# A change to a kernel

A Trainium2 kernel in Tile for eight cores. Each change is traced through the code before it is run; then its result is given, and at the end why.

## The inputs

From the reference program:

~~~python
kernel_name = 'mk_seq_postln_d1_jaxref_r4_2083a7'
~~~

The reference program's inputs, by name, type and shape, before any split over the cores:

~~~text
L0_attn_x: bfloat16 [8, 1024, 256]
L0_attn_ln_g: bfloat16 [256]
L0_attn_ln_b: bfloat16 [256]
L0_attn_w_qkv: bfloat16 [768, 256]
L0_attn_b_qkv: bfloat16 [768]
L0_attn_w_ent: bfloat16 [1, 256]
L0_attn_b_ent: bfloat16 [1]
L0_attn_w_out: bfloat16 [256, 256]
L0_attn_b_out: bfloat16 [256]
L0_ffn_w_gate: bfloat16 [704, 256]
L0_ffn_w_up: bfloat16 [704, 256]
L0_ffn_w_down: bfloat16 [256, 704]
~~~

## The kernel

This version passes the check below.

~~~python
import contextlib
import concourse.bass as bass
import concourse.tile as tile
from concourse import mybir
A = mybir.AluOpType
AF = mybir.ActivationFunctionType
X = mybir.AxisListType.X
F32 = mybir.dt.float32
F16 = mybir.dt.float16
BF = mybir.dt.bfloat16
U16 = mybir.dt.uint16
PSUM = bass.MemoryType.PSUM
P = 128
NT = 8
H = 256
NH = 16
I = 704
IS = I // 8
G = 4
WSLOT = 4 * IS + 6 * 32
SC = 16384.0
RND = 1.5 * 2.0**32
PB = {"s2": 3, "pv": 1}
def input_shard_spec():
    eight = ("core_a", "core_b", "hbm")
    return {
        "L0_attn_x": (eight, None, None),
        "L0_ffn_w_gate": (eight, None),
        "L0_ffn_w_up": (eight, None),
        "L0_ffn_w_down": (eight, None),
    }
def kernel(tc, ins, outs):
    nc = tc.nc
    V, S, T, Q, D = nc.vector, nc.scalar, nc.tensor, nc.gpsimd, nc.sync
    out = outs[0]
    x_d = ins["L0_attn_x"][0]
    wqkv_d = ins["L0_attn_w_qkv"]
    bqkv_d = ins["L0_attn_b_qkv"]
    world = [list(range(8))]
    with contextlib.ExitStack() as es:
        const = es.enter_context(tc.tile_pool(name="const", bufs=1))
        work = es.enter_context(tc.tile_pool(name="work", bufs=4))
        pw = es.enter_context(tc.tile_pool(name="pw", bufs=20))
        ps = es.enter_context(tc.tile_pool(name="ps", bufs=2, space=PSUM))
        def mm(dtype=F32, tag="s2"):
            if dtype == F32:
                return ps.tile([P, 512], F32, name=tag + "f", tag=tag, bufs=PB[tag])
            return ps.tile([P, 1024], dtype, name=tag + "h", tag=tag, bufs=PB[tag])
        def big():
            return ps.tile([P, 2, 512], F32, name="s1", tag="s1", bufs=2)
        warm = const.tile([P, 512], BF, name="warm")
        V.memset(warm[:], 0.0)
        def dummy(n):
            for _ in range(n):
                pt = mm(tag="s2")
                T.matmul(pt[:], warm[:, 0:128], warm[:], start=True, stop=True, skip_group_check=True)
        dummy(14)
        x_sb = const.tile([P, NT, H], BF, name="x_sb")
        xv = x_d.rearrange("(t p) h -> p t h", p=P)
        wq_sb = const.tile([P, 6, H], BF, name="wq_sb")
        wqv = wqkv_d.rearrange("(t p) h -> p t h", p=P)
        wo_sb = const.tile([P, 2, H], BF, name="wo_sb")
        wraw = const.tile([IS, 2, H], BF, name="wraw")
        draw = const.tile([P, 192], BF, name="draw")
        D.dma_start(out=x_sb[:, 0:2, :], in_=xv[:, 0:2, :])
        S.dma_start(out=wq_sb[:, 0:4, :], in_=wqv[:, 0:4, :])
        D.dma_start(out=x_sb[:, 2:4, :], in_=xv[:, 2:4, :])
        S.dma_start(out=x_sb[:, 4:8, :], in_=xv[:, 4:8, :])
        def colvec(name, src):
            b = const.tile([P, 2], BF, name=name + "_b")
            D.dma_start(out=b[:], in_=src.rearrange("(t p) -> p t", p=P))
            f = const.tile([P, 2], F32, name=name + "_f")
            S.copy(f[:], b[:])
            return f
        g_sb = colvec("lng", ins["L0_attn_ln_g"][:])
        b_sb = colvec("lnb", ins["L0_attn_ln_b"][:])
        bqk_b = const.tile([P, 2, G], BF, name="bqk_b")
        V.memset(bqk_b[:], 0.0)
        for r in range(4):
            for s in range(2):
                src = bqkv_d[256 * s : 256 * s + 256].rearrange("(g r d) -> r d g", g=G, r=4)[r]
                D.dma_start(out=bqk_b[32 * r : 32 * r + 16, s, :], in_=src)
        went = const.tile([P, 2], BF, name="went")
        D.dma_start(out=went[:], in_=ins["L0_attn_w_ent"][0].rearrange("(t p) -> p t", p=P))
        bent = const.tile([1, 1], BF, name="bent")
        D.dma_start(out=bent[:], in_=ins["L0_attn_b_ent"][:].unsqueeze(0))
        bv = const.tile([1, H], BF, name="bv")
        D.dma_start(out=bv[:], in_=bqkv_d[512:768].unsqueeze(0))
        bo = const.tile([1, H], BF, name="bo")
        D.dma_start(out=bo[:], in_=ins["L0_attn_b_out"][:].unsqueeze(0))
        S.dma_start(out=wq_sb[:, 4:6, :], in_=wqv[:, 4:6, :])
        S.dma_start(out=wo_sb[:], in_=ins["L0_attn_w_out"].rearrange("(t p) h -> p t h", p=P))
        for s, nm in enumerate(("L0_ffn_w_gate", "L0_ffn_w_up")):
            D.dma_start(out=wraw[:, s, :], in_=ins[nm][:, :])
        V.memset(draw[96:P, 128:192], 0.0)
        for c in range(4):
            n = min(192, I - 192 * c)
            D.dma_start(out=draw[32 * c : 32 * c + 32, 0:n], in_=ins["L0_ffn_w_down"][:, 192 * c : 192 * c + n])
        ident_h = const.tile([P, P], F16, name="ident_h")
        ident_b = const.tile([P, P], BF, name="ident_b")
        ident_f = const.tile([P, P], F32, name="ident_f")
        Q.memset(ident_f[:], 0.0)
        Q.affine_select(out=ident_f[:], in_=ident_f[:], pattern=[[-1, P]], compare_op=A.not_equal, fill=1.0, base=0, channel_multiplier=1)
        V.tensor_copy(ident_b[:], ident_f[:])
        V.tensor_copy(ident_h[:], ident_f[:])
        mk = const.tile([P, 2 * 16 * 32 + 64], BF, name="mk")
        mkL = mk[:, 0:1024].rearrange("p (k b a c) -> p k b a c", k=2, b=4, a=4)
        mkR = mk[:, 1024:1088].rearrange("p (k c) -> p k c", k=2)
        m = slice(0, 32)
        V.memset(mkL[m], 0.0)
        V.memset(mkL[0:1], 1.0)
        V.memset(mkR[m], -1e30)
        Q.affine_select(out=mkR[m, 0, :], in_=mkR[m, 0, :], pattern=[[1, 32]], compare_op=A.is_ge, fill=0.0, base=0, channel_multiplier=-1)
        Q.affine_select(out=mkR[m, 1, :], in_=mkR[m, 1, :], pattern=[[-1, 32]], compare_op=A.is_ge, fill=0.0, base=31, channel_multiplier=-1)
        Q.affine_select(out=mkL[m, 0], in_=mkL[m, 0], pattern=[[1, 4], [-1, 4], [0, 32]], compare_op=A.is_ge, fill=0.0, base=-1, channel_multiplier=0)
        Q.affine_select(out=mkL[m, 1], in_=mkL[m, 1], pattern=[[-1, 4], [1, 4], [0, 32]], compare_op=A.is_ge, fill=0.0, base=-1, channel_multiplier=0)
        for b in range(4):
            Q.affine_select(out=mkL[m, 0, b, b, :], in_=mkL[m, 0, b, b, :], pattern=[[-1, 32]], compare_op=A.not_equal, fill=1.0, base=-1, channel_multiplier=1)
            Q.affine_select(out=mkL[m, 1, b, b, :], in_=mkL[m, 1, b, b, :], pattern=[[1, 32]], compare_op=A.not_equal, fill=1.0, base=-32, channel_multiplier=1)
        for r in range(1, 4):
            D.dma_start(out=mk[32 * r : 32 * r + 32, :], in_=mk[0:32, :])
        ones = const.tile([1, P], BF, name="ones")
        V.memset(ones[:], 1.0)
        nhalf = const.tile([P, 8], F32, name="nhalf")
        V.memset(nhalf[:], -0.5)
        wT = const.tile([P, 2, 2, 512], F16, name="wT")
        V.memset(wT[:], 0.0)
        v_sb = const.tile([P, NT, NH, 32], F16, name="v_sb")
        Q.memset(v_sb[:], 0.0)
        Q.memset(v_sb[:, :, :, 16:17], 1.0)
        bqk = const.tile([P, 2, G], F32, name="bqk")
        S.copy(bqk[:], bqk_b[:])
        onecol = const.tile([P, 1], F32, name="onecol")
        V.tensor_reduce(onecol[:], ident_f[:].rearrange("p (r j) -> p r j", r=4)[:, :, 16:17], mybir.AxisListType.XY, A.add)
        V.scalar_tensor_tensor(bqk[:, 1, :], onecol[:].to_broadcast([P, G]), 32.0, bqk[:, 1, :], A.mult, A.add)
        def masks(dst, r, kind):
            w = slice(32 * r, 32 * r + 32)
            return [
                (dst[:, 128 * g + 32 * b : 128 * g + 32 * b + 32], mkL[w, kind, b].rearrange("p a c -> p (a c)"), mkR[w, kind, :], False)
                for g in range(G) for b in range(4)
            ]
        PASS1, PASS2, SUMS, PREP, POST = 0.0, 0.1, 0.2, 0.3, 0.6
        LAT = {"PE": 0.2, "ACT": 0.17, "DVE": 0.12, "POOL": 0.12}
        clock = dict.fromkeys(LAT, 0.0)
        slot_free = {"s1": [0.0, 0.0], "s2": [0.0] * PB["s2"]}
        slot_used = {"s1": 0, "s2": 0}
        fired, tasks, now = {}, [], [0.0]
        def op(eng, cost, acq=None, n=1, rel=(), hold=False):
            return ("op", eng, cost, acq, n, rel, hold)
        def wait(name, n=1):
            return ("wait", name, n)
        def fire(name, delay=0.0):
            fired.setdefault(name, []).append(now[0] + delay)
        def spawn(gen, prio):
            task = [gen, now[0], prio, None]
            task[3] = next(gen, None)
            if task[3]:
                tasks.append(task)
        def start_of(task):
            while task[3] and task[3][0] == "wait":
                _, name, n = task[3]
                if len(fired.get(name, ())) < n:
                    return None
                task[1] = max(task[1], *fired[name])
                now[0] = task[1]
                task[3] = next(task[0], None)
            if not task[3]:
                return None
            _, eng, _, acq, n, _, _ = task[3]
            t = max(clock[eng], task[1])
            if acq:
                if slot_used[acq] + n > len(slot_free[acq]):
                    return None
                t = max([t] + slot_free[acq][slot_used[acq] : slot_used[acq] + n])
            return t
        def schedule(until=None):
            while tasks and until not in fired:
                best = None
                for task in list(tasks):
                    t = start_of(task)
                    if t is not None and (best is None or t + task[2] < best[0]):
                        best = (t + task[2], t, task)
                tasks[:] = [task for task in tasks if task[3]]
                if best is None:
                    assert not tasks, [(x[0].__name__, x[3]) for x in tasks]
                    return
                _, t, task = best
                _, eng, cost, acq, n, rel, hold = task[3]
                clock[eng] = t + cost
                now[0] = t + cost + LAT[eng]
                k = ()
                if acq:
                    k = tuple((acq, slot_used[acq] + z) for z in range(n))
                    slot_used[acq] += n
                for tag, z in rel:
                    slot_turn[tag][z] = now[0]
                    while len(slot_free[tag]) - SLOTS[tag] in slot_turn[tag]:
                        slot_free[tag].append(slot_turn[tag].pop(len(slot_free[tag]) - SLOTS[tag]))
                task[1] = t if hold else now[0]
                try:
                    task[3] = task[0].send(k)
                except StopIteration:
                    task[3] = None
                tasks[:] = [x for x in tasks if x[3]]
        SLOTS = {tag: len(v) for tag, v in slot_free.items()}
        slot_turn = {tag: {} for tag in slot_free}
        def stats(src, n):
            mv = work.tile([P, n, 2], F32, name="mv", tag=f"mv{n}", bufs=3)
            for t in range(n):
                st = work.tile([P, 6], F32, name="st", bufs=4)
                V.bn_stats(st[:], src(t))
                V.bn_aggr(mv[:, t, :], st[:])
            return mv
        def rstd_of(mv, n, eps):
            ve = work.tile([P, n], F32, name="ve", tag=f"ve{n}", bufs=3)
            V.tensor_scalar(ve[:], mv[:, :, 1], eps, None, A.add)
            rs = work.tile([P, n], F32, name="rs", tag=f"rs{n}", bufs=3)
            Q.tensor_tensor(rs[:], ve[:], nhalf[:, :n], A.pow)
            return rs
        def rstd_nb(mv, eps):
            ve = work.tile([P, 1], F32, name="vev", bufs=4)
            V.tensor_scalar(ve[:], mv[:, 0, 1:2], eps, None, A.add)
            yield op("POOL", 0.5)
            rs = work.tile([P, 1], F32, name="rsv", bufs=4)
            Q.tensor_tensor(rs[:], ve[:], nhalf[:, 0:1], A.pow)
            yield op("DVE", 0.07)
            nb = work.tile([P, 1], F32, name="nb", bufs=4)
            V.tensor_scalar(nb[:], mv[:, 0, 0:1], rs[:, 0:1], -1.0, A.mult, A.mult)
            return rs, nb
        def quant(dst, src, nb, mul_eng, out_eng, exact_ties=False, floor=1e-12, pfx="x", bufs=2, np_=P):
            n = nb * 16
            b3 = lambda ap: ap.rearrange("p (b e) -> p b e", e=16)
            am = work.tile([P, nb], F32, name="am", tag=pfx + "am", bufs=bufs)[:np_]
            yield op("DVE", 0.2 + n * 0.00104)
            V.tensor_reduce(am, b3(src), X, A.max, apply_absolute_value=True)
            V.tensor_scalar(am, am, SC / 6.0, SC * floor, A.mult, A.max)
            yield op("DVE", 0.07 + nb * 0.0063)
            ri = work.tile([P, nb], F32, name="ri", tag=pfx + "ri", bufs=bufs)[:np_]
            V.reciprocal(ri, am)
            v = work.tile([P, n], F16, name="v", tag=pfx + "v", bufs=bufs)[:np_]
            yield mul_op(mul_eng, n)
            mul_eng.tensor_tensor(b3(v), b3(src), ri.unsqueeze(2).to_broadcast([np_, nb, 16]), A.mult)
            u = v.bitcast(U16)
            yield op("DVE", 0.07 + n * 0.00027)
            if exact_ties:
                V.tensor_scalar(u, u, 255, None, A.add)
                V.tensor_scalar(u, u, 0xFE00, None, A.bitwise_and)
            else:
                V.tensor_scalar(u, u, RND, RND, A.add, A.subtract)
            yield mul_op(out_eng, n)
            out_eng.tensor_tensor(b3(dst), b3(v), am.unsqueeze(2).to_broadcast([np_, nb, 16]), A.mult)
        def mul_op(eng, n):
            return op("DVE", 0.07 + n * 0.00104) if eng is V else op("POOL", 0.14 + n * 0.00167)
        wvT = const.tile([P, 2, H], F16, name="wvT")
        woT = const.tile([P, 2, H], F16, name="woT")
        xb = const.tile([P, NT, H], F32, name="xb")
        def out_bias():
            k = yield op("PE", 0.22, acq="s2")
            pt = mm()
            T.matmul(pt[:, 0:H], ones[:, 0:128], bo[:], start=True, stop=True)
            yield op("ACT", 0.27, rel=k)
            bb = const.tile([P, H], F32, name="bb")
            S.activation(bb[:], pt[:, 0:H], AF.Copy, scale=0.1)
            for t in order:
                yield op("POOL", 0.63)
                Q.tensor_tensor(xb[:, t, :], x_sb[:, t, :], bb[:], A.add)
                fire(("xb", t))
        def vo_weights():
            for kt in range(2):
                k = yield op("PE", 0.54, acq="s2")
                pt = mm(BF)
                for t in range(2):
                    T.transpose(pt[:, 128 * t : 128 * t + 128], wq_sb[:, 4 + t, 128 * kt : 128 * kt + 128], ident_b[:])
                    T.transpose(pt[:, 256 + 128 * t : 384 + 128 * t], wo_sb[:, t, 128 * kt : 128 * kt + 128], ident_b[:])
                yield op("ACT", 0.53, rel=k)
                S.copy(wvT[:, kt, :], pt[:, 0:256])
                S.copy(woT[:, kt, :], pt[:, 256:512])
            fire("vo")
        xnT = const.tile([P, 2, NT * P], F16, name="xnT")
        qT = const.tile([P, G, NT * P], F16, name="qT")
        kT = const.tile([P, G, NT * P], F16, name="kT")
        xhs = {}
        def center(t0, nt, eng):
            if t0:
                yield op("DVE", 0.45 * nt)
            mv = stats(lambda t: x_sb[:, t0 + t, :], nt)
            rs = rstd_of(mv, nt, 1e-6)
            if eng is Q:
                yield op("POOL", 0.5 * nt + 0.3)
                nb = work.tile([P, nt], F32, name="nbx", tag=f"nbx{t0}", bufs=1)
                Q.tensor_tensor(nb[:], mv[:, :, 0], rs[:], A.mult)
                Q.tensor_scalar(nb[:], nb[:], -1.0, None, A.mult)
            for t in range(nt):
                xh = const.tile([P, H], F16, name=f"xh{t0 + t}")
                if eng is V:
                    V.tensor_scalar(xh[:], x_sb[:, t0 + t, :], mv[:, t, 0:1], rs[:, t : t + 1], A.subtract, A.mult)
                else:
                    Q.tensor_scalar(xh[:], x_sb[:, t0 + t, :], rs[:, t : t + 1], nb[:, t : t + 1], A.mult, A.add)
                xhs[t0 + t] = xh
            fire(("xh", t0))
        def prep_qk(t0, nt, early):
            n = nt * P
            hs_ = slice(P * t0, P * t0 + n)
            if not early:
                yield wait(("xh", t0))
            for kt in range(2):
                k = yield op("PE", 0.107 * nt, acq="s2", hold=True)
                pb = mm(F16)
                for t in range(nt):
                    T.transpose(pb[:, 128 * t : 128 * t + 128], xhs[t0 + t][:, 128 * kt : 128 * kt + 128], ident_h[:])
                spawn(qk_x(kt, hs_, pb, n, early, k, ("x", t0)), PREP)
            yield wait(("x", t0), 2)
            for g0 in range(0, G, 4 // nt):
                gs = range(g0, g0 + 4 // nt)
                for s, dst in ((0, qT), (1, kT)):
                    one = early and s
                    k = yield op("PE", 0.86, acq="s1" if one else "s2", hold=True)
                    pt = big()[:, 0] if one else mm()
                    for z, g in enumerate(gs):
                        for kt in range(2):
                            T.matmul(pt[:, n * z : n * z + n], wT[:, kt, s, 128 * g : 128 * g + 128], xnT[:, kt, hs_], start=kt == 0, stop=kt == 1, skip_group_check=True)
                    spawn(qk_b(gs, s, dst, hs_, pt, n, early, k, ("qk", t0)), PREP)
            fire(("prep", t0))
        def qk_x(kt, hs_, pb, n, early, k, ev_):
            if early and kt == 0:
                yield op("DVE", 0.4, rel=k)
                V.tensor_scalar(xnT[:, kt, hs_], pb[:, 0:n], g_sb[:, kt : kt + 1], b_sb[:, kt : kt + 1], A.mult, A.add)
            else:
                yield op("ACT", 0.05 + 0.0011 * n, rel=k)
                S.activation(xnT[:, kt, hs_], pb[:, 0:n], AF.Identity, scale=g_sb[:, kt : kt + 1], bias=b_sb[:, kt : kt + 1])
            fire(ev_)
        def qk_b(gs, s, dst, hs_, pt, n, early, k, ev_):
            yield op("DVE" if early and s else "ACT", 0.65, rel=k)
            for z, g in enumerate(gs):
                if early and s:
                    V.tensor_scalar(dst[:, g, hs_], pt[:, n * z : n * z + n], bqk[:, s, g : g + 1], None, A.add)
                else:
                    S.activation(dst[:, g, hs_], pt[:, n * z : n * z + n], AF.Identity, bias=bqk[:, s, g : g + 1])
            fire(ev_)
        gate = const.tile([P, NT], F32, name="gate")
        def prep_v(t0, nt):
            yield wait("vo")
            yield wait(("x", t0), 2)
            gs = slice(t0, t0 + nt)
            k = yield op("PE", 0.1 * nt, acq="s2")
            gp = mm()
            for t in range(t0, t0 + nt):
                for kt in range(2):
                    T.matmul(gp[:, t : t + 1], xnT[:, kt, 128 * t : 128 * t + 128], went[:, kt : kt + 1], start=kt == 0, stop=False)
                T.matmul(gp[:, t : t + 1], ones[:, 0:128], bent[:], start=False, stop=True)
            yield op("ACT", 0.06, rel=k)
            S.activation(gate[:, gs], gp[:, gs], AF.Tanh, scale=0.5)
            yield op("DVE", 0.16)
            V.tensor_scalar(gate[:, gs], gate[:, gs], 0.5, 0.5, A.mult, A.add)
            V.tensor_scalar(gate[:, gs], gate[:, gs], 0.1, 2.0, A.max, A.min)
            for t in range(t0, t0 + nt):
                k = yield op("PE", 0.64, acq="s2")
                pt = mm()
                for kt in range(2):
                    T.matmul(pt[:, 0:H], xnT[:, kt, 128 * t : 128 * t + 128], wvT[:, kt, :], start=kt == 0, stop=False)
                T.matmul(pt[:, 0:H], ones[:, 0:128], bv[:], start=False, stop=True)
                yield op("ACT", 0.36, rel=k)
                S.activation(v_sb[:, t, :, 0:16], pt[:, 0:H].rearrange("p (h d) -> p h d", d=16), AF.Copy, scale=gate[:, t : t + 1])
                fire(("v", t))
        wmine = const.tile([P, WSLOT], BF, name="wmine")
        wall = const.tile([P, 8, WSLOT], BF, name="wall")
        def ffn_weights():
            wq = const.tile([IS, 2 * H], BF, name="wq")
            yield from quant(wq[:], wraw[:].rearrange("p s h -> p (s h)"), 32, Q, Q, exact_ties=True, pfx="w", bufs=1, np_=IS)
            dq = const.tile([P, 192], BF, name="dq")
            yield from quant(dq[:], draw[:], 12, Q, Q, exact_ties=True, pfx="d", bufs=1)
            Q.memset(wmine[64:P, 4 * IS + 160 : WSLOT], 0.0)
            k = yield op("PE", 0.4, acq="s2")
            pt = mm(BF)
            for kt in range(2):
                for s in range(2):
                    o = (2 * kt + s) * IS
                    T.transpose(pt[:, o : o + IS], wq[:, s * H + 128 * kt : s * H + 128 * kt + 128], ident_b[:IS, :IS])
            yield op("ACT", 0.4, rel=k)
            S.copy(wmine[:, 0 : 4 * IS], pt[:, 0 : 4 * IS])
            sl = yield op("PE", 0.65, acq="s2")
            pt = mm(BF)
            for k in range(3):
                for p0 in (0, 64):
                    T.transpose(pt[p0 : p0 + 64, 128 * k : 128 * k + 128], dq[:, 64 * k : 64 * k + 64], ident_b[:])
            yield op("ACT", 0.6, rel=sl)
            down = wmine[:, 4 * IS : WSLOT].rearrange("p (a j c) -> p j a c", a=2, j=3)
            for m in range(6):
                c, k = divmod(m, 3)
                w = slice(64 * (m % 2), 64 * (m % 2) + 64)
                n = 2 if m < 5 else 1
                src = pt[w, 128 * k : 128 * k + 128].rearrange("p (a c j) -> p c a j", a=2, c=2)[:, c]
                S.copy(down[w, m // 2, 0:n], src[:, 0:n])
            yield wait(("max", 7))
            yield op("POOL", 0.2)
            with tc.collective(replica_groups=world, shared_outs=[wall[:]], sems=1) as cw:
                (recv,) = cw.sems
                cw.remote_dma_broadcast_einops(wall[:], wmine[:], remote_sem=recv, repeat="R p f -> S p R f")
                cw.wait_inc(recv, 16, acquire=[wall[:]])
            fire("ffn", 5.0)
        def runs(i, u):
            if u == 0:
                for g in range(G):
                    yield g, i, 1, g
                return
            L, e = 4 * (u - 1), 4 * u
            while L < e:
                g, j = divmod(L, i)
                n = min(i - j, e - L)
                yield g, j, n, L - 4 * (u - 1)
                L += n
        def pass1():
            for i in order:
                for t0 in range(2, i + 1, 2):
                    yield wait(("qk", t0), 4)
                nb = i + 1
                qs = slice(P * i, P * i + P)
                bm = work.tile([P, 4, 4 * nb], F32, name="bm", tag="bm", bufs=3, padded_shape=[P, 4, 32])
                todo = [(u, r0) for u in range(nb) for r0 in (0, 2)]
                while todo:
                    u, r0 = next((e for e in todo if e[1] != busy[0]), todo[0])
                    todo.remove((u, r0))
                    busy[0] = None
                    k = yield op("PE", 0.4 if u else 0.9, acq="s1", hold=True)
                    pt = big()
                    for g, j, n, z in runs(i, u):
                        for s in range(2):
                            w = slice(32 * (r0 + s), 32 * (r0 + s) + 32)
                            T.matmul(pt[:, s, 128 * z : 128 * (z + n)], qT[w, g, qs], kT[w, g, 128 * j : 128 * (j + n)], start=u > 0 or g == 0, stop=True, skip_group_check=True)
                    if u == 0:
                        for pair in zip(*[masks(pt[:, s, :], r0 + s, 0) for s in range(2)]):
                            for dst, l, r, st in pair:
                                T.matmul(dst, l, r, start=st, stop=True, skip_group_check=True)
                    spawn(maxima(i, u, r0, bm, pt, k), PASS1)
        def maxima(i, u, r0, bm, pt, k):
            yield op("DVE", 1.13, rel=k)
            V.tensor_reduce(bm[:, r0 : r0 + 2, 4 * u : 4 * u + 4], pt[:].rearrange("p s (b c) -> p s b c", b=4), X, A.max, negate=True)
            fire(("bm", i))
            if len(fired[("bm", i)]) < 2 * (i + 1):
                return
            yield op("DVE", 0.2)
            nm = work.tile([P, NH], F32, name="nm", bufs=2)
            nv = nm[:].rearrange("p (g r) -> p r g", g=G)
            if i == 0:
                V.tensor_copy(nv, bm[:])
            else:
                V.tensor_reduce(nv, bm[:, :, 4:].rearrange("p r (g j) -> p r g j", g=G), X, A.min)
                V.tensor_tensor(nv, nv, bm[:, :, 0:4], A.min)
            qs = slice(P * i, P * i + P)
            k = yield op("PE", 0.22, acq="s2")
            pt = mm()
            T.transpose(pt[0:NH, 0:P], nm[:], ident_f[:])
            yield op("ACT", 0.16, rel=k)
            mT = work.tile([NH, P], F16, name="mT", bufs=2)
            S.activation(mT[:], pt[0:NH, 0:P], AF.Copy, scale=1.0 / 32.0)
            for g in range(G):
                D.dma_start(out=qT[16:P:32, g, qs], in_=mT[4 * g : 4 * g + 4, :])
            fire(("max", i), 2.4)
        busy = [None]
        po_of, pe_of = {}, {}
        def pass2():
            m = 0
            for i in order:
                yield wait(("max", i))
                qs = slice(P * i, P * i + P)
                for u in range(i + 1):
                    if m >= 4:
                        yield wait(("summed", m - 4))
                    for r0 in (2, 0):
                        k = yield op("PE", 0.4 if u else 0.9, acq="s2", n=2, hold=True)
                        st = [mm(), mm()]
                        for g, j, n, z in runs(i, u):
                            for jj in range(n):
                                c = slice(128 * (z + jj), 128 * (z + jj + 1))
                                for s in range(2):
                                    w = slice(32 * (r0 + s), 32 * (r0 + s) + 32)
                                    T.matmul(st[s][:, c], kT[w, g, 128 * (j + jj) : 128 * (j + jj + 1)], qT[w, g, qs], start=u > 0 or g == 0, stop=True, skip_group_check=True)
                        if u == 0:
                            for pair in zip(*[masks(st[s], r0 + s, 1) for s in range(2)]):
                                for dst, l, r, start in pair:
                                    T.matmul(dst, l, r, start=start, stop=True, skip_group_check=True)
                        busy[0] = r0
                        spawn(exps(m, r0, st, k), PASS2)
                    m += 1
        def exps(m, r0, st, k):
            for s in range(2):
                yield op("ACT", 0.478, rel=k[s : s + 1])
                pe = pw.tile([P, 4, P], F16, name="pe", bufs=20)
                S.activation(pe[:].rearrange("p a b -> p (a b)"), st[s][:], AF.Exp, scale=2.5)
                pe_of[m, r0 + s] = pe
            fire(("pe", m))
        def all_sums():
            m = 0
            for i in order:
                for t in range(i + 1):
                    yield wait(("v", t))
                for u in range(i + 1):
                    yield wait(("pe", m), 2)
                    yield op("PE", 0.54)
                    if u == 0:
                        po = ps.tile([P, G, P], F32, name="po", tag="pv", bufs=PB["pv"])
                    for g, j, n, z in runs(i, u):
                        for jj in range(n):
                            for r in range(4):
                                T.matmul(
                                    po[32 * r : 32 * r + 32, g, :], v_sb[:, j + jj, 4 * g + r, :], pe_of[m, r][:, z + jj, :],
                                    start=u == 0 and g == 0, stop=u == i, skip_group_check=True,
                                )
                    fire(("summed", m))
                    m += 1
                yield op("ACT", 0.478)
                ou = const.tile([P, G, P], F16, name=f"ou{i}")
                S.activation(ou[:], po[:], AF.Copy, scale=1.0 / 64.0)
                ou_of[i] = ou
                spawn(post(i), POST + 0.01 * order.index(i))
            fire("attention")
        ou_of = {}
        def layer_norm(dst, src, eps):
            yield op("DVE", 0.75)
            mv = stats(lambda t: src, 1)
            rs, nb = yield from rstd_nb(mv, eps)
            yield op("ACT", 0.49)
            S.activation(dst, src, AF.Identity, scale=rs[:, 0:1], bias=nb[:, 0:1])
        def post(i):
            ou = ou_of[i]
            idx = order.index(i)
            if idx >= LANES:
                yield wait(("posted", order[idx - LANES]))
            yield wait(("xb", i))
            k = yield op("PE", 0.54, acq="s2")
            pt = mm(F16)
            for g in range(G):
                T.transpose(pt[:, 128 * g : 128 * g + 128], ou[:, g, :], ident_h[:])
            ph = pt[:, 0:512].rearrange("p (h j) -> p h j", j=32)
            yield op("DVE", 0.165)
            rl = work.tile([P, NH], F32, name="rl")
            V.reciprocal(rl[:], ph[:, :, 16])
            yield op("DVE", 0.335, rel=k)
            on = work.tile([P, H], F16, name="on")
            V.tensor_tensor(on[:].rearrange("p (h d) -> p h d", d=16), ph[:, :, 0:16], rl[:].unsqueeze(2).to_broadcast([P, NH, 16]), A.mult)
            k = yield op("PE", 0.21, acq="s2")
            pt = mm(F16)
            for kt in range(2):
                T.transpose(pt[:, 128 * kt : 128 * kt + 128], on[:, 128 * kt : 128 * kt + 128], ident_h[:])
            yield op("ACT", 0.264, rel=k)
            oT = work.tile([P, H], F16, name="oT")
            S.copy(oT[:], pt[:, 0:H])
            k = yield op("PE", 0.43, acq="s2")
            pa = mm()
            for kt in range(2):
                T.matmul(pa[:, 0:H], oT[:, 128 * kt : 128 * kt + 128], woT[:, kt, :], start=kt == 0, stop=kt == 1)
            yield op("DVE", 0.335, rel=k)
            y = work.tile([P, H], F32, name="y")
            x1 = work.tile([P, H], F32, name="x1")
            V.scalar_tensor_tensor(y[:], pa[:, 0:H], 0.1, xb[:, i, :], A.mult, A.add)
            yield from layer_norm(x1[:], y[:], 1e-5)
            xq = work.tile([P, H], BF, name="xq")
            yield from quant(xq[:], x1[:], 16, Q, Q, pfx="x", bufs=4)
            k = yield op("PE", 0.21, acq="s2")
            pt = mm(BF)
            for kt in range(2):
                T.transpose(pt[:, 128 * kt : 128 * kt + 128], xq[:, 128 * kt : 128 * kt + 128], ident_b[:])
            yield op("ACT", 0.264, rel=k)
            xqT = work.tile([P, H], BF, name="xqT")
            S.copy(xqT[:], pt[:, 0:H])
            yield wait("ffn")
            twice = "attention" not in fired
            hs = work.tile([P, I], F32, name="hs")
            for c in range(2):
                k = yield op("PE", 1.17, acq="s1", hold=True)
                pg = big()
                for s in range(2):
                    for kt in range(2):
                        o = (2 * kt + s) * IS
                        T.matmul(
                            pg[:, s, 0 : I // 2].rearrange("p (r j) -> p r j", r=4), xqT[:, 128 * kt : 128 * kt + 128], wall[:, 4 * c : 4 * c + 4, o : o + IS],
                            start=kt == 0, stop=kt == 1,
                        )
                spawn(gated(i, c, pg, hs, k, twice), POST + 0.01 * idx)
            yield wait(("hs", i), 2)
            hq = work.tile([P, I], BF, name="hq")
            yield from quant(hq[:], hs[:], 44, Q, Q, floor=2e-12 if twice else 1e-12, pfx="h", bufs=4)
            k = yield op("PE", 0.75, acq="s2")
            pt = mm(BF)
            for j in range(6):
                w = min(128, I - 128 * j)
                T.transpose(pt[:w, 128 * j : 128 * j + 128], hq[:, 128 * j : 128 * j + w], ident_b[:])
            yield op("ACT", 0.74, rel=k)
            hqT = work.tile([P, 6, P], BF, name="hqT")
            S.copy(hqT[:, 0:5, :], pt[:, 0:640].rearrange("p (j q) -> p j q", q=P))
            S.copy(hqT[0:64, 5, :], pt[0:64, 640:768])
            k = yield op("PE", 1.39, acq="s2")
            pf = mm()
            for j in range(6):
                w = min(128, I - 128 * j)
                o = 4 * IS + 32 * j
                T.matmul(pf[:, 0:H].rearrange("p (r c) -> p r c", r=8), hqT[:w, j, :], wall[:w, :, o : o + 32], start=j == 0, stop=j == 5)
            yield op("DVE", 0.335, rel=k)
            y2 = work.tile([P, H], F32, name="y2")
            yo = const.tile([P, H], BF, name=f"yo{i}")
            V.scalar_tensor_tensor(y2[:], pf[:, 0:H], 0.5 if twice else 1.0, x1[:], A.mult, A.add)
            yield from layer_norm(yo[:], y2[:], 1e-5)
            fire(("posted", i))
            yield op("POOL", 0.1)
            cc = ccs[0]
            cc.remote_dma_broadcast_einops(ev[i][:], yo[:], remote_sem=cc.sems[i], repeat="R p f -> S p R f")
            sent.append(i)
            if len(sent) > 1:
                store(sent[-2])
        def store(i):
            ccs[0].wait_inc(ccs[0].sems[i], 16, acquire=[ev[i][:]])
            D.dma_start(out=out.rearrange("b (t p) h -> t p b h", p=P)[i], in_=ev[i][:])
        def gated(i, c, pg, hs, k, twice):
            w = I // 2
            yield op("ACT", 0.344)
            sg = work.tile([P, w], F32, name="sg")
            if twice:
                S.activation(sg[:], pg[:, 0, 0:w], AF.Tanh, scale=0.5)
                yield op("DVE", 0.435)
                V.scalar_tensor_tensor(sg[:], sg[:], 1.0, pg[:, 0, 0:w], A.add, A.mult)
            else:
                S.activation(sg[:], pg[:, 0, 0:w], AF.Silu)
            yield op("DVE", 0.435, rel=k)
            V.tensor_tensor(hs[:, w * c : w * c + w], sg[:], pg[:, 1, 0:w], A.mult)
            fire(("hs", i))
        order = [1, 3, 5, 7, 6, 4, 2, 0]
        LANES = 4
        ev = [const.tile([P, 8, H], BF, name=f"ev{i}") for i in range(NT)]
        ccs, sent = [], []
        with tc.manual_schedule(engines={mybir.EngineType.PE, mybir.EngineType.DVE, mybir.EngineType.Activation}):
            for _ in center(0, 2, V):
                pass
            for kt in range(2):
                pt = mm(BF)
                for t in range(4):
                    T.transpose(pt[:, 128 * t : 128 * t + 128], wq_sb[:, t, 128 * kt : 128 * kt + 128], ident_b[:])
                for s in range(2):
                    S.copy(
                        wT[:, kt, s, :].rearrange("p (g r j) -> p g r j", g=G, r=4)[:, :, :, 0:16],
                        pt[:, 256 * s : 256 * s + 256].rearrange("p (g r j) -> p g r j", g=G, r=4),
                    )
            spawn(prep_qk(0, 2, True), PREP)
            schedule()
            clock.update(dict.fromkeys(clock, max(clock.values())))
            now[0] = max(clock.values())
            spawn(pass1(), PASS1)
            spawn(pass2(), PASS2)
            spawn(all_sums(), SUMS)
            spawn(center(2, 2, Q), PREP)
            spawn(center(4, 2, Q), PREP)
            spawn(center(6, 2, Q), PREP)
            spawn(prep_qk(2, 2, False), PREP)
            spawn(vo_weights(), PREP + 0.01)
            spawn(prep_v(0, 2), PREP + 0.02)
            spawn(prep_qk(4, 2, False), PREP + 0.03)
            spawn(prep_qk(6, 2, False), PREP + 0.035)
            spawn(prep_v(2, 2), PREP + 0.04)
            spawn(prep_v(4, 2), PREP + 0.05)
            spawn(prep_v(6, 2), PREP + 0.055)
            spawn(ffn_weights(), PREP + 0.06)
            spawn(out_bias(), PREP + 0.07)
            schedule("ffn")
            with tc.collective(replica_groups=world, shared_outs=[e[:] for e in ev], sems=8) as cc:
                ccs.append(cc)
                schedule()
                store(sent[-1])
~~~

## The check

Each version is built for the chip and then run in the instruction-level simulator with its race detector on. The run must end, and the outputs must be finite and agree with the reference within bounds. A version can fail by a data race, a semaphore race, a deadlock, NaN or inf, wrong values, a read of memory that it has not written, or a refusal by the build. The simulator fills memory that was never written with NaN and refuses most reads of bytes that still belong to an earlier tile. Tile gives a tile its slot at its first write; tiles of one tag take their slots in the order in which the code first writes them, while other ready work may be reordered; a deadlock over slots is found when the kernel is built. The race detector takes semaphore waits and drains, with what follows from them, as order. Queue order serves between TensorE's matmuls and transposes, except in the row-tile case below; on another engine it does not order a compute instruction's write after an earlier compute instruction's read, whatever the distance. It also counts as data races, when nothing orders them, two engines on one PSUM bank and 32-partition quadrant, reads included; two matmuls from different row tiles of one tiling mode into one bank and quadrant; and two Pool instructions in which different Q7 cores both read or both write the same 16 partitions, the cores being counted from each operand's start partition. A wait on an engine's compute instruction covers its earlier compute instructions. Most reads of SBUF or PSUM bytes last written under another tensor's name are refused, padding included.

## Change 1, to the kernel above

~~~diff
--- before.py
+++ after.py
@@ -151,8 +151,8 @@
             return ("wait", name, n)
         def fire(name, delay=0.0):
             fired.setdefault(name, []).append(now[0] + delay)
-        def spawn(gen, prio):
-            task = [gen, now[0], prio, None]
+        def spawn(gen, prio, held=0):
+            task = [gen, now[0], prio, None, held]
             task[3] = next(gen, None)
             if task[3]:
                 tasks.append(task)
@@ -178,8 +178,8 @@
                 best = None
                 for task in list(tasks):
                     t = start_of(task)
-                    if t is not None and (best is None or t + task[2] < best[0]):
-                        best = (t + task[2], t, task)
+                    if t is not None and (best is None or t + (0.0 if task[4] > 0 else task[2]) < best[0]):
+                        best = (t + (0.0 if task[4] > 0 else task[2]), t, task)
                 tasks[:] = [task for task in tasks if task[3]]
                 if best is None:
                     assert not tasks, [(x[0].__name__, x[3]) for x in tasks]
@@ -197,6 +197,7 @@
                     while len(slot_free[tag]) - SLOTS[tag] in slot_turn[tag]:
                         slot_free[tag].append(slot_turn[tag].pop(len(slot_free[tag]) - SLOTS[tag]))
                 task[1] = t if hold else now[0]
+                task[4] += (0 if hold else len(k)) - len(rel)
                 try:
                     task[3] = task[0].send(k)
                 except StopIteration:
@@ -308,7 +309,7 @@
                 pb = mm(F16)
                 for t in range(nt):
                     T.transpose(pb[:, 128 * t : 128 * t + 128], xhs[t0 + t][:, 128 * kt : 128 * kt + 128], ident_h[:])
-                spawn(qk_x(kt, hs_, pb, n, early, k, ("x", t0)), PREP)
+                spawn(qk_x(kt, hs_, pb, n, early, k, ("x", t0)), PREP, 1)
             yield wait(("x", t0), 2)
             for g0 in range(0, G, 4 // nt):
                 gs = range(g0, g0 + 4 // nt)
@@ -319,7 +320,7 @@
                     for z, g in enumerate(gs):
                         for kt in range(2):
                             T.matmul(pt[:, n * z : n * z + n], wT[:, kt, s, 128 * g : 128 * g + 128], xnT[:, kt, hs_], start=kt == 0, stop=kt == 1, skip_group_check=True)
-                    spawn(qk_b(gs, s, dst, hs_, pt, n, early, k, ("qk", t0)), PREP)
+                    spawn(qk_b(gs, s, dst, hs_, pt, n, early, k, ("qk", t0)), PREP, 1)
             fire(("prep", t0))
         def qk_x(kt, hs_, pb, n, early, k, ev_):
             if early and kt == 0:
@@ -431,7 +432,7 @@
                         for pair in zip(*[masks(pt[:, s, :], r0 + s, 0) for s in range(2)]):
                             for dst, l, r, st in pair:
                                 T.matmul(dst, l, r, start=st, stop=True, skip_group_check=True)
-                    spawn(maxima(i, u, r0, bm, pt, k), PASS1)
+                    spawn(maxima(i, u, r0, bm, pt, k), PASS1, 1)
         def maxima(i, u, r0, bm, pt, k):
             yield op("DVE", 1.13, rel=k)
             V.tensor_reduce(bm[:, r0 : r0 + 2, 4 * u : 4 * u + 4], pt[:].rearrange("p s (b c) -> p s b c", b=4), X, A.max, negate=True)
@@ -480,7 +481,7 @@
                                 for dst, l, r, start in pair:
                                     T.matmul(dst, l, r, start=start, stop=True, skip_group_check=True)
                         busy[0] = r0
-                        spawn(exps(m, r0, st, k), PASS2)
+                        spawn(exps(m, r0, st, k), PASS2, 2)
                     m += 1
         def exps(m, r0, st, k):
             for s in range(2):
@@ -576,7 +577,7 @@
                             pg[:, s, 0 : I // 2].rearrange("p (r j) -> p r j", r=4), xqT[:, 128 * kt : 128 * kt + 128], wall[:, 4 * c : 4 * c + 4, o : o + IS],
                             start=kt == 0, stop=kt == 1,
                         )
-                spawn(gated(i, c, pg, hs, k, twice), POST + 0.01 * idx)
+                spawn(gated(i, c, pg, hs, k, twice), POST + 0.01 * idx, 1)
             yield wait(("hs", i), 2)
             hq = work.tile([P, I], BF, name="hq")
             yield from quant(hq[:], hs[:], 44, Q, Q, floor=2e-12 if twice else 1e-12, pfx="h", bufs=4)
@@ -623,7 +624,7 @@
             yield op("DVE", 0.435, rel=k)
             V.tensor_tensor(hs[:, w * c : w * c + w], sg[:], pg[:, 1, 0:w], A.mult)
             fire(("hs", i))
-        order = [1, 3, 5, 7, 6, 4, 2, 0]
+        order = [1, 3, 7, 6, 5, 4, 2, 0]
         LANES = 4
         ev = [const.tile([P, 8, H], BF, name=f"ev{i}") for i in range(NT)]
         ccs, sent = [], []
~~~

### Trace

1. The hunks in order.
   - `spawn` gains `held=0`, and a task becomes `[gen, now[0], prio, None, held]`.
   - The choice key becomes `t + (0.0 if task[4] > 0 else task[2])`.
   - After each chosen op, `task[4] += (0 if hold else len(k)) - len(rel)`.
   - Six spawns get a held count: `qk_x`, `qk_b`, `maxima` and `gated` get 1 and `exps` gets 2 (tags s1, s2). `qk_x` and `qk_b` are in `prep_qk`.
   - `order` becomes `[1, 3, 7, 6, 5, 4, 2, 0]`. This reorders bm, nm, mT, pe, po, ou, the post lanes and the sends. No operand shape changes.

2. List layout. `start_of` reads indices 1 and 3 and unpacks `task[3]`, and `best` is a triple. The fifth element is read only at index 4. Every task is built in `spawn`, so no short list exists.

3. Does the count return to zero?
   - `vo_weights`: the PE op has `k` of length 1 and no hold, so +1. The ACT op with `rel=k` gives 0. Second trip the same.
   - `pass2`: `n=2, hold=True` adds 0. `exps` starts at 2 and each `rel=k[s : s + 1]` removes 1, giving 1 and then 0.
   - `gated` starts at 1. Its first ACT op has empty `rel`, and `op("DVE", 0.435, rel=k)` brings it to 0.
   - `post`: PE +1, the reciprocal op leaves 1, the `on` op with `rel=k` gives 0.
   - `maxima`: 1, then 0 after the reduce. Its transpose gives 1, and `op("ACT", 0.16, rel=k)` gives 0.
   - The increment runs before `send(k)`, and `rel` comes from the op just issued. No task is left boosted.

4. Can the new key emit an illegal PSUM order? The key only ranks tasks that `start_of` accepts. An acquiring op still needs `slot_used[acq] + n <= len(slot_free[acq])`, and slots are appended only when a `rel` op is chosen. A third s1 tile, or a fourth s2 tile, is therefore written in code only after the reader of the tile that held the slot has been chosen. Holders need only ACT or DVE to release and never acquire a second slot of the tag first, so no circular hold arises.

5. PSUM size: s1 is 2 slots of 2 banks, s2 is 3 banks and pv is 1, which totals 8. Unchanged.

6. Row tiles. Bank `pt[:, s]` in pass 1 and `st[s]` in pass 2 take scores from row tile `r0 + s` only, and `masks` uses the same `w`. When a bank passes to another row tile, the release is a DVE or ACT read that waited on the former matmuls, and the new write waits on that read. A changed interleaving keeps this chain. `start=u > 0 or g == 0` depends on `u` and `g`, not on position in `order`.

7. The new order, first trips. `i=1` waits for no t0 and uses the early `("qk", 0)` data. `i=3` waits for t0=2. `i=7`, now third, waits for t0=2, 4 and 6, four fires each: g0 in {0, 2} by two values of s gives four `qk_b`. These come from `prep_qk`, which needs `("xh", t0)` from `center` and s2 slots, not pass 1. The wait ends.

8. Middle and last trips. `i=7` has 8 units and 16 `maxima`; the test `2 * (i + 1)` is 16. The last, `i=0`, has 2. The `order` list still holds each of 0..7 once, so 36 units and eight posts remain.

9. pe slots: `bufs=20` and four tiles per unit. Unit m begins after `("summed", m - 4)`, so at most units m-3..m are live, 16 tiles. For `i=7`, `all_sums` waits for every `("v", t)`. While pass 2 stalls, `prep_v` still gets s2, because `exps` releases without waiting for sums. po has one slot, and `all_sums` emits the `ou` read before the next po write.

10. bm (3), nm (2), mT (2). Only two `maxima` can hold s1, so bm spans at most neighbouring query tiles. An nm lives until its transpose, at priority 0. The shortest gap two tiles apart is nm(4) to nm(0), eight reduces of 1.13, about 9 µs. mT is freed by the SP DMAs emitted right after its write.

11. Does qT row 16 change too early? `D.dma_start(out=qT[16:P:32, g, qs]...` is emitted after all pass-1 matmuls of that `i`, and pass 2 waits for `("max", i)`. Tile orders both on qT bytes. The next `i` uses other columns.

12. Collective. `ffn_weights` waits for `("max", 7)`, now earlier. `schedule("ffn")` returns after that task fires, then `cc` is opened and appended. A post touches `ccs[0]` only past `yield wait("ffn")`, so the list is filled. Work such as `prep_v` or later mT DMAs may now fall inside the second context; mT DMAs of later tiles did so in the former order too, and they have no use of its semaphores.

13. Sends and stores: each `i` uses `cc.sems[i]` and `ev[i]` once. `store(sent[-2])` plus the final `store(sent[-1])` covers all eight, whatever order they finish in. Cores run the same code, and each store follows its own send, so no cross-core cycle forms.

14. Post lanes. `LANES = 4` with four-buffer tags (y, x1, xq, hs, hq quant). Lane idx waits for `("posted", order[idx - LANES])`, which indexes the new list consistently, and `out_bias` fires `("xb", t)` for every t. sg has four slots, and at most two `gated` tasks hold s1.

15. mv1 has only three buffers with four lanes. Could a fourth `stats` be emitted before the first lane's `nb` read? That would be a DVE cycle at build. An mv lives from stats through Pool `pow` (0.5) to `nb`, about 0.75 µs with latency, while three further stats need 2.25 µs of DVE. All four lanes would have to meet in layer norm, and none would then be using Pool for `quant`. Lanes are staggered by attention units and by PE work. The model makes this unlikely, though no wait excludes it; the exact times cannot be settled by hand.

16. Values. `twice` is evaluated once per post, after ffn, and its 0.5 and 2e-12 floor go together, so either branch gives the same result. A moved switching point changes nothing beyond rounding.

17. Weighing. No certain fault was found. The riskiest place is the mv1 slot count under the new timing, then nm, where the DVE spacing closes it. For PSUM, the `slot_used`/`slot_free` test closes the new priority. The forecast is a pass, with a slot deadlock as the remaining risk.

Verdict before the run: it passes the check (chance of passing: 83 in 100).

### Result

The version passed the check.

## Why change 1 passed

A near version deadlocked:

~~~text
concourse.bass_interp.DeadlockException: Deadlock detected!
Tile nm_1932 (needed by I-1933, InstTensorReduce from kernel.py::447) is waiting for a slot of tag 'nm' (without tag= or offset=, a tile's tag is its name) of pool 'work' (bufs=2); all of that tag's slots are held by nm_1672, nm_1812.
Tile s1_1942 (needed by I-1943, InstMatmult from kernel.py::429) is waiting for a slot of tag 's1' (without tag= or offset=, a tile's tag is its name) of pool 'ps' (bufs=2); all of that tag's slots are held by s1_1891, s1_1935.
If the tiles on a line above must be live at the same time, raise bufs= for their tag or give some of them another tag.
[cut]
~~~

From that version to this one (the hunks that bear on the fault; 5 others are left out):

~~~diff
--- before.py
+++ after.py
@@ -152,6 +152,6 @@
         def fire(name, delay=0.0):
             fired.setdefault(name, []).append(now[0] + delay)
-        def spawn(gen, prio):
-            task = [gen, now[0], prio, None]
+        def spawn(gen, prio, held=0):
+            task = [gen, now[0], prio, None, held]
             task[3] = next(gen, None)
             if task[3]:
@@ -179,6 +179,6 @@
                 for task in list(tasks):
                     t = start_of(task)
-                    if t is not None and (best is None or t + task[2] < best[0]):
-                        best = (t + task[2], t, task)
+                    if t is not None and (best is None or t + (0.0 if task[4] > 0 else task[2]) < best[0]):
+                        best = (t + (0.0 if task[4] > 0 else task[2]), t, task)
                 tasks[:] = [task for task in tasks if task[3]]
                 if best is None:
@@ -198,4 +198,5 @@
                         slot_free[tag].append(slot_turn[tag].pop(len(slot_free[tag]) - SLOTS[tag]))
                 task[1] = t if hold else now[0]
+                task[4] += (0 if hold else len(k)) - len(rel)
                 try:
                     task[3] = task[0].send(k)
~~~

The place most easily broken is `nm` with `bufs=2`. `maxima` writes it on DVE, but its slot frees only after `T.transpose(pt[0:NH, 0:P], nm[:], ident_f[:])`, which must first get an s2 slot. The code scheduler counts only s1 and s2, never `nm`. The s2 turns are also strictly ordered: the `while ... in slot_turn[tag]` loop appends nothing until the oldest holder releases.

The near version has the same new `order` and ranks every ready op by `t + task[2]`. A task holding s2 whose releasing op waits for DVE, in pass 1 only a `post` (at 0.6 or more, before its `rel=k` op), loses to each ready pass-1 reduce at 0.0. Those reduces recycle s1 without s2, so they run on while the transposes stay unissued.

The message shows the end: `nm_1932` finds both slots held, and an s1 matmul waits behind `s1_1891` and `s1_1935`. Likely their DVE readers sit behind the blocked reduce, and the `nm` transposes behind the blocked matmul on PE.

This version tracks holding with `task[4] += ...` and gives a holder key `t + 0.0`. Equal keys go to the older task, since the test is `<`. The holder releases, s2 turns over, and the transposes are written in time. The deciding rules are that slots are taken at first write in code order, which comes from the check, and that inside `tc.manual_schedule` PE, DVE and Activation each issue in the order written, so a write without a slot holds up everything behind it on its engine; the message names the tags and the tiles that hold them.

On a chip. No chip run of this version is shown, and a pass in the simulator leaves that open.

The trace in hindsight. Step 1's "Six spawns get a held count" is a miscount: the diff changes five, the ones it names. Step 4's slot test stands unchanged in the near version, which deadlocked, so its "no circular hold arises" holds only for the counted tags by themselves: the cycle ran through `nm` and s1. The trace never saw what the boost is for. Step 17's "then nm, where the DVE spacing closes it" is false: the near version keeps that spacing and deadlocks on `nm`. Step 10's eight reduces (9.04 µs) is a right count for tile 4 to tile 0. But the blocked write was an `InstTensorReduce`, and `i == 0` uses `tensor_copy`. With tiles finishing in order, the smallest remaining gap is 5 to 2, 10 + 6 = 16 reduces, 18.08 µs, and it still failed. Spacing bounds nothing while s2 is stuck; the held key does. Step 15 rested on modelled timing; the pass settles `mv1` for this build.

To carry over. When a build-time list scheduler tracks only some slot tags, check whether a low-priority task holding a tracked slot can be starved by ready higher-priority work, and which untracked tags fill up meanwhile; distance in time between their writes does not bound that.
